# A change to a kernel

A Trainium2 kernel in raw Bass. Each change is traced through the code before it is run; then its result is given, and at the end why.

## The inputs

The reference program's inputs, by name, type and shape:

~~~text
L0_attn_hidden_states: float32 [8, 512, 128]
L0_attn_attention_mask: float32 [4, 128]
L0_attn_rel_embeddings: float32 [64, 128]
L0_attn_Wq: float32 [128, 128]
L0_attn_bq: float32 [128]
L0_attn_Wk: float32 [128, 128]
L0_attn_bk: float32 [128]
L0_attn_Wv: float32 [128, 128]
L0_attn_bv: float32 [128]
L0_attn_Wo: float32 [128, 128]
L0_attn_bo: float32 [128]
L0_attn_ln_scale: float32 [128]
L0_attn_ln_bias: float32 [128]
L0_ffn_weight: float32 [128, 128]
L1_attn_Wz_f: float32 [128, 128]
L1_attn_bz_f: float32 [128]
L1_attn_Wh_f: float32 [128, 128]
L1_attn_bh_f: float32 [128]
L1_attn_Wz_b: float32 [128, 128]
L1_attn_bz_b: float32 [128]
L1_attn_Wh_b: float32 [128, 128]
L1_attn_bh_b: float32 [128]
L1_attn_W_out: float32 [256, 128]
L1_attn_b_out: float32 [128]
L1_ffn_w_router: float32 [128, 8]
L1_ffn_wi: float32 [8, 128, 512]
L1_ffn_wo: float32 [8, 512, 128]
L2_attn_context: float32 [2, 256, 96]
L2_attn_Wq: float32 [128, 1024]
L2_attn_Wk: float32 [96, 1024]
L2_attn_Wv: float32 [96, 1024]
L2_attn_Wout: float32 [1024, 128]
L2_attn_bout: float32 [128]
L2_ffn_W_r: float32 [128, 128]
L2_ffn_W_k: float32 [128, 128]
L2_ffn_W_v: float32 [128, 128]
L2_ffn_mu_r: float32 [128]
L2_ffn_mu_k: float32 [128]
L3_attn_qkv_w: float32 [384, 128]
L3_attn_qkv_b: float32 [384]
L3_attn_kn_g: float32 [8]
L3_attn_kn_b: float32 [8]
L3_attn_vn_g: float32 [8]
L3_attn_vn_b: float32 [8]
L3_attn_temperature: float32 [16, 1, 1]
L3_attn_attn_bias: float32 [16, 8, 8]
L3_attn_p1_w: float32 [128, 128]
L3_attn_p1_b: float32 [128]
L3_attn_p2_w: float32 [128, 128]
L3_attn_p2_b: float32 [128]
L3_ffn_norm_g: float32 [128]
L3_ffn_norm_b: float32 [128]
L3_ffn_slot_g: float32 [128]
L3_ffn_slot_b: float32 [128]
L3_ffn_scale: float32 [1]
L3_ffn_slot_embeds: float32 [16, 64, 128]
L3_ffn_Wg: float32 [16, 128, 256]
L3_ffn_bg: float32 [16, 256]
L3_ffn_Wu: float32 [16, 128, 256]
L3_ffn_bu: float32 [16, 256]
L3_ffn_Wd: float32 [16, 256, 128]
L3_ffn_bd: float32 [16, 128]
~~~

## The kernel

This version passes the check below. Parts that the changes do not touch are left out, as marked.

~~~python
import numpy as np
from contextlib import ExitStack
import concourse.bass as bass
from concourse import mybir
F32 = mybir.dt.float32
F32R = mybir.dt.float32r
BF = mybir.dt.bfloat16
ACT = mybir.ActivationFunctionType
ALU = mybir.AluOpType
AX = mybir.AxisListType
NB, NT, NH = 8, 32, 16
SEQ = 512
NBH = NB * NH
SLOTS = 6
FRAME_D = (0, 576, 256, 832)
ROW_D = 4 * 128 + 64
ROW = ROW_D + FRAME_D[3] + 192
BACK_D = ROW_D - 64
BACK = BACK_D + FRAME_D[3] + 192
# ... lines 20 to 33 left out
def constants():
# ... lines 35 to 46 left out
    bc, bd = buckets(47, 48), buckets(17, 16)
# ... lines 48 to 59 left out
    c["rev"] = np.tile(np.arange(8, 0, -1).astype(np.float32)[None, :], (128, 1))
# ... lines 61 to 72 left out
    def wait_ge(self, sem, value):
        if value > self.seen.get(sem.name, 0):
            self.seen[sem.name] = value
            self.e.wait_ge(sem, value)
    def step(self, ins):
        self.n += 1
        ins.then_inc(self.own, 1)
    def settle(self):
        self.wait_ge(self.own, self.n)
class Arena:
    def __init__(self, nc, ar, at):
        self.nc, self.ar, self.at, self.top, self.n = nc, ar, at, 0, 0
# ... lines 85 to 90 left out
    def take(self, *dims, rows=128):
        n = int(np.prod(dims))
        ap = self.ar[0:rows, self.top:self.top + n]
        self.top += -(-n // 8) * 8
        assert self.top <= self.ar.shape[1], self.top
        return self.view(ap, dims)
# ... lines 97 to 105 left out
def bc(ap, shape):
    return ap.to_broadcast(shape)
# ... lines 108 to 113 left out
def mm(pe, out, lhsT, rhs, start, stop):
    return pe.e.matmul(out, lhsT, rhs, start=start, stop=stop)
# ... lines 116 to 119 left out
def act(ac, out, in_, func, bias=0.0, scale=1.0, accum=None):
    return ac.e.activation(out, in_, func, bias=bias, scale=scale, accum_out=accum)
def copy(ac, out, in_):
    return ac.e.activation(out, in_, ACT.Copy, bias=0.0, scale=1.0)
def ts(en, out, in0, s1, s2, op0, op1=None):
    if op1 is None:
        return en.e.tensor_scalar(out, in0, s1, None, op0)
    return en.e.tensor_scalar(out, in0, s1, s2, op0, op1)
def tt(en, out, in0, in1, op):
    return en.e.tensor_tensor(out, in0, in1, op)
def stt(dv, out, in0, s, in1, op0, op1):
    return dv.e.scalar_tensor_tensor(out, in0, s, in1, op0, op1)
def red(dv, out, in_, op):
    return dv.e.tensor_reduce(out, in_, AX.X, op)
def minus_max(dv, out, in_):
    return dv.e.tensor_reduce(out, in_, AX.X, ALU.max, negate=True)
def stats(dv, mv, st, src):
    n = src.shape[1]
    for i in range(n):
        dv.step(dv.e.bn_stats(st[:, i, :], src[:, i, :]))
# ... lines 140 to 142 left out
def newton(dv, y, v, tmp):
    dv.step(dv.e.reciprocal(y, tmp))
    dv.settle()
    dv.step(tt(dv, tmp, y, y, ALU.mult))
    dv.settle()
    dv.step(tt(dv, tmp, tmp, v, ALU.mult))
    dv.settle()
# ... lines 150 to 155 stand in the diff
        def sem(name):
            return ctx.enter_context(nc.semaphore(name))
        def sb(name, shape):
            return ctx.enter_context(nc.sbuf_tensor(name, shape, F32))
        X = sb("X", [128, NT, 128])
        xn_at = -(-nc.sbuf_base // 32) * 32
        XN = sb("XN", [128, NT, 128])
        xt_at = -(-nc.sbuf_base // 32) * 32
        XT = sb("XT", [128, NT * 128])
        ident192 = sb("ident", [128, 192])
        ident, halves_swapped = ident192[:, 0:128], ident192[:, 64:192]
        NMV, NY = sb("NMV", [128, NT, 2]), sb("NY", [128, NT])
        ar_at = -(-nc.sbuf_base // 32) * 32
        AR = sb("AR", [128, 40624])
        XNr = nc.alloc_sbuf_tensor_at("XNr", [128, NT, 128], F32R, offset=xn_at)
        XTr = nc.alloc_sbuf_tensor_at("XTr", [128, NT * 128], F32R, offset=xt_at)
        PS = ctx.enter_context(nc.psum_tensor("PS", [128, 8, 512], F32))
        scr = nc.dram_tensor("scr", [SLOTS, 128 * ROW], F32, kind="Internal").ap()
        qsc = nc.dram_tensor("qsc", [2 * QSZ], BF, kind="Internal").ap()
        pgd = nc.dram_tensor("pgd", [128, 3, 256], BF, kind="Internal").ap()
# ... lines 176 to 179 left out
        n_v, n_q, n_y, n_xd, n_xp, n_tr, n_xt = (sem("n_" + k) for k in ("v", "q", "y", "xd", "xp", "tr", "xt"))
        def norm_tiles(ar):
            return dict(st=ar.take(NT, 6), mv=ar.take(NT, 2), y=ar.take(NT), v=ar.take(NT), tmp=ar.take(NT))
        def norm_stats(dv, L, t, c, known):
            sl = slice(8 * c, 8 * c + 8)
# ... lines 185 to 188 left out
            ts(dv, t["v"][:, sl], mv[:, sl, 1], 1e-5, None, ALU.add).then_inc(n_v, 1)
        def norm_scale(dv, L, t, c, pool, known):
            sl = slice(8 * c, 8 * c + 8)
            mv = NMV if known else t["mv"]
            dv.wait_ge(n_v, 4 * L + c + 1)
            dv.wait_ge(n_q, 4 * L + c + 1)
            newton(dv, t["y"][:, sl], t["v"][:, sl], t["tmp"][:, sl]).then_inc(n_y, 1)
            dv.wait_ge(n_y, 4 * L + c + 1)
# ... lines 197 to 206 left out
        def norm_po(po, L, t, pool, known):
            mv = NMV if known else t["mv"]
            for c in range(4):
                po.wait_ge(n_y, 4 * L + c + 1)
# ... lines 211 to 213 left out
        def norm_root(ac, L, t, c):
            sl = slice(8 * c, 8 * c + 8)
# ... lines 216 to 220 left out
        def norm_xt1(ac, L, k, bank):
            ac.wait_ge(n_tr, 8 * L + k + 1)
            copy(ac, XT[:, k * 512:k * 512 + 512], PS[:, bank, :]).then_inc(n_xt, 1)
# ... lines 224 to 226 left out
        def norm_tr(pe, L, k, pooled, bank):
            pe.wait_ge(n_xd, 4 * L + k // 2 + 1)
# ... lines 229 to 238 left out
        A0 = Arena(nc, AR, ar_at)
        PTN = 6
        ptb = A0.take(PTN, 4, 512)
        wq, wk, wv, wo, sw = (A0.take(128) for _ in range(5))
        steps, window, bvt = A0.take(2, 128), A0.take(256), A0.take(128)
        colb, pat, mask16, far, gdif = A0.take(2), A0.take(3), A0.take(16), A0.take(2), A0.take(1)
# ... lines 245 to 253 left out
        XF = A0.take(3, 512)
        PARTS = [A0.take16(3, 512) for _ in range(3)]
# ... lines 256 to 266 left out
        PB = [A0.take(512) for _ in range(PBN)]
        TMP = A0.take(2, 4, 128)
        CT = A0.take(4, 4, 4, 8)
        RD = A0.take(4, 4)
        MX = A0.take(8)
        T1 = A0.take(4, 128)
        XR = A0.take(512)
# ... lines 274 to 286 stand in the diff
        pv_mm, os_c = sem("l0_pv"), sem("l0_os")
        m_mm, m_ac, m_dv, sp_a, sp_p = (sem("l0_" + k) for k in ("m_mm", "m_ac", "m_dv", "sp_a", "sp_p"))
        tn_v, tn_q, tn_n, t1_ok = (sem("l0_" + k) for k in ("tn_v", "tn_q", "tn_n", "t1"))
        qw = [sem(f"l0_qw{k}") for k in range(2)]
        opl = [sem(f"l0_opl{k}") for k in range(OPN)]
        opu = [sem(f"l0_opu{k}") for k in range(2)]
# ... lines 293 to 303 stand in the diff
            if 1 <= b < NB:
                uses += [(k, b - 1, 3 if k == "heads" else 0) for k in ("heads", "ct", "mo", "sw") if ENDS[k] == r]
            if 2 <= b < NB and r == ENDS["xt"]:
                uses.append(("xt", b - 2, 0))
            if b + 1 < NB:
                uses += [(k, b + 1, 0) for k, at in AHEAD.items() if r == at]
            if b < NB and r in HEADS:
                uses.append(("heads", b, HEADS.index(r)))
            return uses
        order = [(k, 0, 0) for k in ("q", "k", "far", "g0", "v")]
# ... lines 314 to 316 left out
        number, emptied, n_ac, n_dv = {}, [], 0, 0
        for i, use in enumerate(order):
# ... lines 319 to 329 left out
        def l0_pe(pe):
            pe.wait_ge(ld_id, 16)
            pe.wait_ge(ld_pos, 64)
            mm(pe, PS[0:64, 7, 0:128], relT, wk, True, True).then_inc(set_mm, 1)
            pe.wait_ge(set_dv, 1)
            mm(pe, PS[:, 6, 0:256], posk, oh[:, 0:256], True, True)
            mm(pe, PS[:, 6, 256:258], posk, oh[:, 256:258], True, True).then_inc(set_mm, 1)
# ... lines 337 to 341 left out
            def small_mm(use):
# ... lines 343 to 346 left out
                elif what == "far":
                    pe.wait_ge(*emptied[number["q", b, 0]])
                    pe.wait_ge(*emptied[number["k", b, 0]])
# ... lines 350 to 352 left out
                elif what == "g0":
                    pe.wait_ge(*emptied[number["k", b, 0]])
# ... lines 355 to 475 left out
        def l0_dv(dv):
# ... lines 477 to 510 left out
            def pattern(k):
# ... lines 512 to 514 left out
                if k < 2:
                    ts(dv, flat(OPU[k]), zero, pat[:, 2:3], None, ALU.add).then_inc(op_init, 1)
# ... lines 517 to 524 left out
            def v_out(b):
                dv.wait_ge(m_mm, number["v", b, 0] + 1)
                dv.wait_ge(po_init, VA_0)
                if b >= 2:
                    dv.wait_ge(pv_mm, 4 * (b - 1))
                tt(dv, VA[b % 2][:, :, :, 0:8], PS[:, B_M, :].rearrange("p (q h d) -> p q h d", q=4, h=16),
                   bc(bvt.rearrange("p (h d) -> p h d", h=16).unsqueeze(1), [128, 4, 16, 8]), ALU.add).then_inc(m_dv, 1)
# ... lines 532 to 552 left out
            def most(v):
# ... lines 554 to 557 left out
            def heads_out(b, g):
                ps = PS[:, B_M, :].rearrange("p (q h r) -> p q h r", q=4, h=4)
                dv.wait_ge(m_mm, number["heads", b, g] + 1)
# ... lines 561 to 563 left out
                if b and g == 0:
                    dv.wait_ge(m_mm, number["ct", b - 1, 0] + 1)
                tt(dv, CT[:, :, g, :, :], ps[:, :, :, 0:8], bc(RD.unsqueeze(3), [128, 4, 4, 8]), ALU.mult).then_inc(m_dv, 1)
            def tail(b, k):
                ps, xs = quarters(PS[:, B_M, :]), slice(b * 4, b * 4 + 4)
                if k == 0:
                    dv.wait_ge(m_mm, number["mo", b, 0] + 1)
# ... lines 571 to 578 stand in the diff
                    dv.settle()
                    if b:
                        dv.step(ts(dv, lv[:, 4:8], NMV[:, 4 * b - 4:4 * b, 1], 1e-5, None, ALU.add))
                    ts(dv, lv[:, 0:4], lmv[:, :, 1], 1e-7, None, ALU.add).then_inc(tn_v, 1)
                elif k == 2:
# ... lines 584 to 598 stand in the diff
                                     ALU.subtract, ALU.mult)
                        ins.then_inc(tn_n, 1)
                else:
                    dv.wait_ge(t1_ok, b + 1)
                    stats(dv, NMV[:, xs, :], nst4, X[:, xs, :])
# ... lines 604 to 607 left out
            for u in range(STEPS0 + 1):
# ... lines 609 to 614 left out
                if 0 <= u - 1 < 4 * NBH:
                    most(u - 1)
                if 1 <= b < NB:
                    if r == ENDS["heads"] + 1:
# ... lines 619 to 634 stand in the diff
            copy(ac, PGS[:, 0], PGF).then_inc(set_ac, 1)
            ac.wait_ge(set_dv, 5)
# ... lines 637 to 639 left out
            def xf_out(what, b):
                ps, k = PS[:, B_M, :], ("q", "k", "far", "g0").index(what)
                ac.wait_ge(m_mm, number[what, b, 0] + 1)
# ... lines 643 to 652 left out
            def split_ac(b, k, half):
                n = 64 if k == 2 else 128
                P, x, tmp = PARTS[k][0:n], XF[0:n, k, :], XR[0:n]
                if half == 0:
                    ac.wait_ge(*emptied[number[("q", "k", "far")[k], b, 0]])
# ... lines 658 to 660 left out
                else:
                    ac.wait_ge(sp_p, 6 * b + 2 * k + 1)
                    copy(ac, P[:, 1], tmp).then_inc(sp_a, 1)
# ... lines 664 to 668 left out
            def p_out(v):
                n, ib = divmod(v, 4)
                ac.wait_ge(t_mm, v + 1)
                if n >= PTN:
                    ac.wait_ge(pv_mm, (n - PTN) // 4 + 1)
                copy(ac, ptb[:, n % PTN, :, ib * 128:ib * 128 + 128], quarters(PS[:, 3 + v % 2, :])).then_inc(to_a, 1)
            def os_out(G):
                ac.wait_ge(pv_mm, G + 1)
                if G:
                    ac.wait_ge(m_mm, number["heads", (G - 1) // 4, (G - 1) % 4] + 1)
                copy(ac, OS, PS[:, B_PV, :]).then_inc(os_c, 1)
            def ct_out(b):
# ... lines 681 to 690 stand in the diff
            xf_out("q", 0)
            xf_out("k", 0)
            split_ac(0, 0, 0)
            norm_root(ac, 0, NT0, 1)
            xf_out("far", 0)
            split_ac(0, 0, 1)
            xf_out("g0", 0)
# ... lines 698 to 710 left out
            act(ac, sw, sw, ACT.Sign).then_inc(sgn, 1)
            for u in range(STEPS0 + 1):
# ... lines 713 to 725 left out
                if k == 0 and 0 <= G < 4 * NB:
                    os_out(G)
# ... lines 728 to 742 stand in the diff
                po.wait_ge(sp_a, 6 * b + 2 * k + 1 + half)
                po.wait_ge(sp_p, 6 * b + 2 * k + half)
                if half == 0:
                    if b >= 4:
                        po.wait_ge(m_mm, number["xt", b - 4, 0] + 1)
                    tt(po, tmp, x, P[:, 0], ALU.subtract).then_inc(sp_p, 1)
                else:
                    tt(po, P[:, 2], tmp, P[:, 1], ALU.subtract).then_inc(sp_p, 1)
            def corr(n, x):
                b, h = divmod(n, 16)
                step = G0A[b % 2][:, x, :, h:h + 1]
                po.wait_ge(*emptied[number["g0", b, 0]])
                if n >= 1:
                    po.wait_ge(g_o, 2 * (n - 1) + x + 1)
                tt(po, TMP[:, x], bc(steps[:, x].unsqueeze(1), [128, 4, 128]), bc(step, [128, 4, 128]), ALU.mult).then_inc(p_cr, 1)
            def own_band(n):
# ... lines 759 to 763 left out
                tt(po, W[:, 192:960].rearrange("p (f c) -> p f c", f=3), strided(C[:, 64:192], (128, 3), (1, 256)),
                   bc(window.unsqueeze(1), [128, 3, 256]), ALU.mult).then_inc(p_w, 1)
            def tail(b):
                xs = slice(b * 4, b * 4 + 4)
                po.wait_ge(tn_n, max(1, 2 * b))
                po.wait_ge(ld[0], 13 * 16)
                po.step(tt(po, T1, T1, bc(lnsc.unsqueeze(1), [128, 4, 128]), ALU.mult))
                po.settle()
                po.step(tt(po, T1, T1, bc(lnb.unsqueeze(1), [128, 4, 128]), ALU.add))
# ... lines 773 to 778 stand in the diff
                ts(po, XN[:, i, :], X[:, i, :], NT0["mv"][:, i, 0:1], NT0["y"][:, i:i + 1], ALU.subtract, ALU.mult).then_inc(n_xp, 1)
            norm7(0)
            for k in range(3):
                split(0, k, 0)
                norm7(k + 1)
# ... lines 784 to 790 left out
            for u in range(STEPS0 + 1):
# ... lines 792 to 797 left out
                if ib == 2 and n + 5 < NBH:
                    corr(n + 5, 0)
# ... lines 800 to 808 stand in the diff
            sp.e.dma_start(pgd, PGS).then_inc(pg_w, 16)
            sp.wait_ge(pg_w, 16)
            sp.wait_ge(po_init, PGO_0)
            for k, parts in enumerate(((0, 1, 2, 0, 1, 0), (0, 0, 0, 1, 1, 2))):
                for x, part in enumerate(parts):
                    src = bass.AP(pgd.tensor, part * 256 + k * 128, [[768, 8], [8 * 768, 16], [1, 128]])
                    sp.e.dma_start(PGO[8 * x:8 * x + 8, k], src).then_inc(pg_r, 16)
# ... lines 816 to 858 left out
            def read(n):
# ... lines 860 to 864 left out
                src = bass.AP(scr.tensor, n % SLOTS * 128 * ROW + 64, [[ROW - 1, 128], [1, BACK]])
                sp.e.dma_start(CD[n % 3], src).then_inc(rd[n % 3], 16)
# ... lines 867 to 877 left out
            for dst, name in ((lnsc, "l0_lnsc"), (lnb, "l0_lnb"), (bot, "l0_bot")):
                sp.e.dma_start(dst, a[name]).then_inc(ld[0], 16)
# ... lines 880 to 892 left out
        def after_l0(en):
            en.wait_ge(s_mm, 4 * NBH)
            en.wait_ge(m_mm, len(order))
            en.wait_ge(os_c, 4 * NB)
            en.wait_ge(m_ac, n_ac)
            en.wait_ge(m_dv, n_dv)
            en.wait_ge(tn_q, NB)
# ... lines 900 to 902 left out
            en.wait_ge(to_a, 4 * NBH)
            en.wait_ge(s_ex, 4 * NBH)
# ... lines 905 to 923 stand in the diff
        EO1 = A1.take(4, 8, 128)
        HT = [A1.take(4, 512) for _ in range(2)]
        HT += [quarters(AR[0:128, zg_at:zg_at + 2048])]
        DD = [A1.take(8, 64) for _ in range(5)]
        DR = [A1.rounded(f"DR{k}", 8, 64) for k in range(3)]
        xl1_at = A1.top
        XL1 = A1.rounded("XL1", NT, 128)
        XH1 = XTr[:, :].rearrange("p (a b) -> p a b", b=128)
        CTB = [quarters(t) for t in (*A_, Z_[0])]
        on_po, cx_dv, u_mm, a_ac, g_dv, gz_po, sc_dv, bo_po, so_mm, so_dv = (
            sem("l1_" + k) for k in ("ones", "c1x", "u_mm", "sig", "g_dv", "gz_po", "scan", "bout", "so_mm", "so_dv"))
        rt_mm, rt_dv = (sem("l1_rt_" + k) for k in ("mm", "dv"))
        xh_ac, xl_po, d_dv, di_mm, xin_ac = (sem("l1_" + k) for k in ("xh", "xl", "d", "di_mm", "xin"))
        up_mm, ge_ac, dn_mm, eo_dv = (sem("l1_" + k) for k in ("up_mm", "gelu", "dn_mm", "eo"))
        cd_dv, cd_po, ct_mm, cc_ac, cm_mm, cx1_dv = (sem("l1_" + k) for k in ("cd_dv", "cd_po", "ct_mm", "cc", "cm_mm", "cx"))
# ... lines 939 to 949 stand in the diff
            after_l0(sp)
            for dst, name in ((wi, "wi"), (wo2, "wo2")):
                sp.e.dma_start(dst, a[name]).then_inc(ld[1], 16)
            sp.wait_ge(di_mm, NT)
            for dst, name in ((wkT, "l2_wkT"), (wqT, "l2_wqT"), (wvT, "l2_wvT"), (wout2, "l2_wout"), (ctxT, "ctxT")):
                sp.e.dma_start(dst, a[name]).then_inc(ld_w2, 16)
        def l1_pe(pe, small_mm):
# ... lines 957 to 959 left out
            def tokens(b):
                pe.wait_ge(*(emptied[number["xt", b, 0]] if b < LAST else (m_ac, n_ac + 1)))
            def unit(u):
# ... lines 963 to 967 left out
                mm(pe, PS[:, 2 * u % 4, :], w1[2 * d], xb, True, True).then_inc(u_mm, 1)
                if u >= 2:
                    pe.wait_ge(g_dv, u - 1)
                mm(pe, PS[:, (2 * u + 1) % 4, :], w1[2 * d + 1], xb, True, True).then_inc(u_mm, 1)
            def scan_out(b):
# ... lines 973 to 976 left out
                for q in range(4):
                    sl = slice(q * 128, q * 128 + 128)
# ... lines 979 to 981 left out
            def trail():
                v1, v2 = (E.rearrange("p (b q) e -> p b q e", q=4) for E in (E1, E2))
                pe.wait_ge(rt_dv, 2)
                pe.wait_ge(on_po, 1)
                for k, v in enumerate((v1, v2)):
                    ov = PS[:, 7, 256 * k:256 * k + 256].rearrange("p (b q e) -> p b q e", q=4, e=8)
                    for q in range(4):
                        prev = [(v, j) for j in range(q)] + ([(v1, j) for j in range(4)] if k else [])
                        ins = mm(pe, ov[:, :, q, :], trile, v[:, :, q, :], True, not prev)
                        for x, (pv_, j) in enumerate(prev):
                            ins = mm(pe, ov[:, :, q, :], ones128, pv_[:, :, j, :], False, x == len(prev) - 1)
                ins.then_inc(rt_mm, 1)
            for u in range(16):
                unit(u)
                for what, b, g in (("heads", LAST, 3), ("ct", LAST, 0), ("mo", LAST, 0), ("sw", LAST, 0), ("xt", LAST - 1, 0)):
                    if u == END0[what]:
                        small_mm((what, b, g))
# ... lines 999 to 1006 stand in the diff
                if u == END0["tr7"]:
                    pe.wait_ge(xn_dv, NB)
                    pe.wait_ge(*emptied[number["xt", LAST - 1, 0]])
                    for q in range(4):
                        ins = tr(pe, PS[:, 7, q * 128:q * 128 + 128], XN[:, 4 * LAST + q, :])
                    ins.then_inc(m_mm, 1)
# ... lines 1013 to 1018 left out
            for g in range(8):
# ... lines 1020 to 1022 left out
                for q in range(4):
# ... lines 1024 to 1029 left out
                    mm(pe, ps, XL1[:, i, :], Df, False, q == 3).then_inc(di_mm, 1)
# ... lines 1031 to 1042 left out
            pe.wait_ge(rt_dv, 3)
# ... lines 1044 to 1073 left out
                        ins = tr(pe, PS[:, i % 2, c * 128:c * 128 + 128], Df[:, c * 128:c * 128 + 128])
                    ins.then_inc(ct_mm, 1)
# ... lines 1076 to 1122 stand in the diff
                dv.wait_ge(u_mm, 2 * u + 2)
                dv.wait_ge(a_ac, 3 * u + 3)
                stt(dv, G, PS[:, (2 * u + 1) % 4, :], c1x[:, 2 * d + 1:2 * d + 2], G, ALU.add, ALU.max).then_inc(g_dv, 1)
            def scan(u):
                rv = slice(None, None, -1) if u % 2 else slice(None)
                H = H_[u % 4]
# ... lines 1129 to 1132 left out
                dv.e.tensor_tensor_scan(H if not u % 2 else H[:, :], A_[u % 3][:, rv], G_[u % 3][:, rv], 0.0,
                                        ALU.mult, ALU.add).then_inc(sc_dv, 1)
            def scan_out(b):
                xs = slice(b * 4, b * 4 + 4)
                dv.wait_ge(so_mm, b + 1)
                dv.wait_ge(bo_po, b + 1)
                tt(dv, X[:, xs, :], X[:, xs, :], quarters(PS[:, 4 + b % 2, :]), ALU.add).then_inc(so_dv, 1)
            def normed(b):
                dv.settle()
# ... lines 1142 to 1178 stand in the diff
            for i in range(NT):
                if i >= 3:
                    dv.wait_ge(di_mm, i - 2)
                tt(dv, DR[i % 3], bc(iota.unsqueeze(1), [128, 8, 64]), bc(PRI[:, i, :].unsqueeze(2), [128, 8, 64]),
                   ALU.is_equal).then_inc(d_dv, 1)
            dv.wait_ge(a_ac, 49)
            dv.step(red(dv, s8, PROB, ALU.add))
# ... lines 1186 to 1188 left out
            tt(dv, PROB, PROB, col(s8), ALU.mult).then_inc(rt_dv, 1)
# ... lines 1190 to 1194 left out
            dv.wait_ge(rt_dv, 4)
            for u in range(NT + 5):
                i = u - 5
                if 0 <= i < NT:
                    dv.wait_ge(cm_mm, i + 1)
                    tt(dv, X[:, i, :], X[:, i, :], PS[:, 4 + i % 4, 0:128], ALU.add).then_inc(cx1_dv, 1)
                i = u
                if i < NT:
                    if i >= 5:
                        dv.wait_ge(ct_mm, i - 4)
# ... lines 1205 to 1211 stand in the diff
                d = u % 2
                p0, p1 = PS[:, 2 * u % 4, :], PS[:, (2 * u + 1) % 4, :]
# ... lines 1214 to 1217 left out
                act(ac, A_[u % 3], p0, ACT.Sigmoid, bias=c1x[:, 2 * d:2 * d + 1], scale=-1.0).then_inc(a_ac, 1)
                act(ac, Z_[u % 3], p0, ACT.Sigmoid, bias=c1[:, 2 * d:2 * d + 1]).then_inc(a_ac, 1)
                ac.wait_ge(u_mm, 2 * u + 2)
# ... lines 1221 to 1241 stand in the diff
                    copy(ac, XH1[:, i, :], XN[:, i, :]).then_inc(xh_ac, 1)
                if g:
# ... lines 1244 to 1255 left out
            for i in range(NT):
                ac.wait_ge(ct_mm, i + 1)
# ... lines 1258 to 1273 stand in the diff
                    tt(po, xb, xb, bc(bout.unsqueeze(1), [128, 4, 128]), ALU.add).then_inc(bo_po, 1)
            after_l0(po)
            for i in range(NT):
                po.wait_ge(xh_ac, i + 1)
                tt(po, XL1[:, i, :], XN[:, i, :], XH1[:, i, :].bitcast(F32), ALU.subtract).then_inc(xl_po, 1)
            po.wait_ge(rt_dv, 4)
            for i in range(NT):
                if i >= 5:
                    po.wait_ge(ct_mm, i - 4)
                for e in (1, 5):
                    ins = ts(po, DD[i % 5][:, e, :], iota, PRI[:, i, e:e + 1], PROB[:, i, e:e + 1], ALU.is_equal, ALU.mult)
                ins.then_inc(cd_po, 1)
# ... lines 1286 to 1292 left out
        MH = [A2.rounded(f"MH{k}", 8, 512) for k in range(2)]
        VW = [A2.rounded(f"VW{k}", 4, 8, 128) for k in range(2)]
# ... lines 1295 to 1297 left out
        A2.top = xl1_at
# ... lines 1299 to 1301 left out
        A2.top = base2
        GU = [A2.take(1024, rows=96) for _ in range(2)]
        NT2 = norm_tiles(A2)
        A2.top = base2
# ... lines 1306 to 1327 left out
        for use in order2:
# ... lines 1329 to 1338 left out
        def l2_pe(pe):
# ... lines 1340 to 1361 left out
            def scores(v):
                bh, q = divmod(v, 4)
                b, h = divmod(bh, 8)
                sl = slice((4 * b + q) * 128, (4 * b + q) * 128 + 128)
# ... lines 1366 to 1390 left out
            def misc(what, b):
# ... lines 1392 to 1399 left out
                for q in range(4):
                    sl = slice(q * 128, q * 128 + 128)
# ... lines 1402 to 1420 left out
        def l2_dv(dv):
# ... lines 1422 to 1432 left out
            for b in range(NB):
                sl = slice(b * 512, b * 512 + 512)
# ... lines 1435 to 1448 left out
            def o_out(b):
                xs = slice(b * 4, b * 4 + 4)
# ... lines 1451 to 1459 left out
            def lo(v):
                bh, q = divmod(v, 4)
                sl = slice(q * 128, q * 128 + 128)
# ... lines 1463 to 1471 left out
            def norm(v):
# ... lines 1473 to 1499 left out
        def l2_ac(ac):
# ... lines 1501 to 1505 left out
            for k in range(16):
                h = k // 2
                j, g = divmod(h, 2)
                dst = MH[0][:, h, :] if k % 2 == 0 else VW[0][:, j, 4 * g:4 * g + 4, :].rearrange("p h c -> p (h c)")
# ... lines 1510 to 1512 left out
            for b in range(NB):
                sl = slice(b * 512, b * 512 + 512)
# ... lines 1515 to 1552 left out
        def l2_po(po):
# ... lines 1554 to 1556 left out
            def norm(v):
# ... lines 1558 to 1560 left out
            for u in range(NV2 + 6):
# ... lines 1562 to 1569 left out
                for b in range(NB):
                    xs = slice(b * 4, b * 4 + 4)
# ... lines 1572 to 1601 left out
        A3.top = save3
# ... lines 1603 to 1614 left out
        A3.top = base3
        eo_at = A3.top
        EO = A3.take(8, NB, 128)
        A3.top = eo_at
# ... lines 1619 to 1626 left out
        A3.top = base3
# ... lines 1628 to 1632 left out
        A3.top = slt_at
# ... lines 1634 to 1668 left out
        def l3_pe(pe):
# ... lines 1670 to 1672 left out
            def front(what, b):
                n = cnt_pe[what, b] - 1
                ps = PS[:, f_bank[what, b], :]
                sl = slice(b * SEQ, b * SEQ + SEQ)
# ... lines 1677 to 1708 left out
            def scores(v):
                b, p = divmod(v, 8)
                sl, sp_ = slice(b * SEQ, b * SEQ + SEQ), slice(p * 128, p * 128 + 128)
# ... lines 1712 to 1752 left out
        def l3_dv(dv):
# ... lines 1754 to 1760 left out
            def front(what, b):
                k = b % 2
                xs, src = slice(b * 4, b * 4 + 4), XN[:, 4 * b:4 * b + 4, :]
# ... lines 1764 to 1818 left out
                elif what == "lo":
                    sl = slice(b * SEQ, b * SEQ + SEQ)
# ... lines 1821 to 1840 left out
                else:
                    x = int(what == "slo1")
                    sl = slice(x * 512, x * 512 + 512)
# ... lines 1844 to 1852 left out
            def lo(v):
                g, q = divmod(v, 4)
                sl = slice(q * 128, q * 128 + 128)
# ... lines 1856 to 1864 left out
            def norm(v):
# ... lines 1866 to 1880 left out
        def l3_ac(ac):
# ... lines 1882 to 1886 left out
            def front(what, b):
                sl = slice(b * SEQ, b * SEQ + SEQ)
# ... lines 1889 to 1948 left out
        def l3_po(po):
# ... lines 1950 to 1954 left out
            def front(what, b):
                xs, src = slice(b * 4, b * 4 + 4), XN[:, 4 * b:4 * b + 4, :]
# ... lines 1957 to 2094 left out
        def co_pe(pe):
            def scores(v):
                i, x = divmod(v, 2)
                sl, sx = slice(i * 128, i * 128 + 128), slice(x * 512, x * 512 + 512)
# ... lines 2099 to 2228 left out
        def run_ac(g):
            ac = Engine(g, own["ac"])
            for dst, name in ((wk, "l0_wk"), (bkt, "l0_bkt")):
                ac.e.dma_start(dst, a[name]).then_inc(ld_pos, 16)
            ac.e.dma_start(X[:, :, :], a["x"]).then_inc(ld_x, 16)
            ac.e.dma_start(wo, a["l0_wo"]).then_inc(ld[0], 16)
            l1_ac(ac, *l0_ac(ac))
# ... lines 2236 to 2240 left out
            ex_ac(ac)
            after_experts(ac)
# ... lines 2243 to 2249 stand in the diff
            l3_po(po)
            after_slots(po)
            ex_po(po)
        def run_sp(g):
            sp = Engine(g, own["sp"])
            sp.e.dma_start(ident192[:, :], a["ident"]).then_inc(ld_id, 16)
            for dst, name in ((relT, "relT"), (oh, "oh")):
                sp.e.dma_start(dst, a[name]).then_inc(ld_pos, 16)
            for dst, name in ((wq, "l0_wq"), (colb, "l0_cols"), (mask16, "mask16"), (pat, "pat"), (wv, "l0_wv"), (bvt, "l0_bvt"),
                              (steps, "steps"), (window, "window"), (sw, "l0_sw")):
                sp.e.dma_start(dst, a[name]).then_inc(ld[0], 16)
# ... lines 2261 to 2269 left out
            sp.e.dma_start(out, X[:, :, :]).then_inc(o_st, 16)
# ... lines 2271 to 2339 left out
~~~

## The check

Each version is built for the chip and then run in the instruction-level simulator with its race detector on. The run must end, and the outputs must be finite and agree with the reference within bounds. A version can fail by a data race, a semaphore race, a deadlock, NaN or inf, wrong values, a read of memory that it has not written, or a refusal by the build. The simulator fills memory that was never written with NaN and refuses most reads of bytes that still belong to an earlier tile.

## Change 1, to the kernel above

~~~diff
--- before.py
+++ after.py
@@ -150,6 +150,12 @@
     dv.step(ts(dv, tmp, tmp, -0.5, 1.5, ALU.mult, ALU.add))
     dv.settle()
     return tt(dv, y, y, tmp, ALU.mult)
+def newton3(dv, y, v, tmp):
+    dv.step(stt(dv, y, tmp, -0.5, tmp, ALU.mult, ALU.mult))
+    dv.settle()
+    dv.step(tt(dv, y, y, v, ALU.mult))
+    dv.settle()
+    return stt(dv, y, y, 1.5, tmp, ALU.add, ALU.mult)
 def program(nc, a, out):
     ctx = ExitStack()
     with ctx:
@@ -274,13 +280,14 @@
         CTT = flat(T1)
         nst4 = A0.take(4, 6)
         lst, lmv, ly, lv, ltmp = A0.take(4, 6), A0.take(4, 2), A0.take(8), A0.take(8), A0.take(8)
+        minus_half = A0.take(8)
         NT0 = dict(st=flat(PB[0].rearrange("p (a b) -> p a b", b=1))[:, 0:192].rearrange("p (a b) -> p a b", b=6),
                    mv=PB[1][:, 0:64].rearrange("p (a b) -> p a b", b=2),
                    y=PB[2][:, 0:32], v=PB[2][:, 64:96], tmp=PB[2][:, 128:160])
         B_PV, B_G, B_M = 5, 6, 7
         dv_init, po_init, op_init = sem("dv_init"), sem("po_init"), sem("op_init")
         PT_0, GG_0 = 1, 4
-        PGO_0, VA_0 = 1, 3
+        PGO_0, VA_0, HALF_0 = 1, 3, 4
         sgn, set_mm, set_dv, set_ac, sel_ok, pg_w, pg_r = (sem("set_" + k) for k in ("sgn", "mm", "dv", "ac", "sel", "pgw", "pgr"))
         s_mm, s_ad, s_mx, s_ex, t_mm, to_a = (sem("l0_" + k) for k in ("s_mm", "s_ad", "s_mx", "s_ex", "t_mm", "to_a"))
         g_mm, g_o, p_cr, p_w = (sem("l0_" + k) for k in ("g_mm", "g_o", "p_cr", "p_w"))
@@ -293,11 +300,12 @@
         wr = [sem(f"l0_wr{k}") for k in range(2)]
         rd = [sem(f"l0_rd{k}") for k in range(3)]
         STEPS0 = 4 * NBH + 14
-        AHEAD = {"q": 1, "k": 3, "far": 13, "g0": 15, "v": 35}
+        AHEAD = {"q": 1, "k": 3, "far": 13, "g0": 15, "v": 51}
         XF_OUT = {2: "q", 4: "k", 14: "far", 16: "g0"}
         SPLIT_AT = 5
         HEADS = (33, 47, 62)
-        ENDS = {"heads": 17, "ct": 19, "mo": 29, "sw": 31, "root": 34, "norm": 36, "sum": 38, "xt": 45, "last": 48}
+        ENDS = {"heads": 17, "ct": 19, "mo": 29, "stats": 32, "root": 34, "norm": 41, "tokens": 44, "sw": 45, "sum": 47, "xt": 49,
+                "last": 57}
         def small(u):
             b, r = divmod(u, 64)
             uses = []
@@ -571,8 +579,6 @@
                     dv.wait_ge(ld[0], 13 * 16)
                     tt(dv, T1, ps, bc(bot.unsqueeze(1), [128, 4, 128]), ALU.add).then_inc(m_dv, 1)
                 elif k == 1:
-                    dv.wait_ge(m_mm, number["sw", b, 0] + 1)
-                    tt(dv, X[:, xs, :], ps, X[:, xs, :], ALU.add).then_inc(m_dv, 1)
                     dv.wait_ge(*emptied[number["mo", b, 0]])
                     dv.settle()
                     stats(dv, lmv, lst, T1)
@@ -584,15 +590,20 @@
                     dv.wait_ge(tn_v, b + 1)
                     dv.wait_ge(tn_q, b + 1)
                     w = 8 if b else 4
-                    dv.step(newton(dv, ly[:, 0:w], lv[:, 0:w], ltmp[:, 0:w]))
+                    dv.step(newton3(dv, ly[:, 0:w], lv[:, 0:w], ltmp[:, 0:w]))
                     dv.settle()
                     for q in range(4):
                         ins = ts(dv, T1[:, q, :], T1[:, q, :], lmv[:, q, 0:1], ly[:, q:q + 1], ALU.subtract, ALU.mult)
                     ins.then_inc(tn_n, 1)
+                elif k == 3:
+                    dv.wait_ge(m_mm, number["sw", b, 0] + 1)
+                    tt(dv, X[:, xs, :], ps, X[:, xs, :], ALU.add).then_inc(m_dv, 1)
+                elif k == 5:
                     if b:
                         done = 6 * min(b + 3, NB)
                         dv.wait_ge(sp_p, done)
                         dv.wait_ge(sp_a, done)
+                        dv.settle()
                         dv.step(dv.e.tensor_copy(NY[:, 4 * b - 4:4 * b], ly[:, 4:8]))
                         for i in range(4 * b - 4, 4 * b):
                             ins = ts(dv, XR[:, i % 4 * 128:i % 4 * 128 + 128], X[:, i, :], NMV[:, i, 0:1], ly[:, 4 + i % 4:5 + i % 4],
@@ -619,16 +630,20 @@
                         heads_out(b - 1, 3)
                     if r == ENDS["mo"] + 1:
                         tail(b - 1, 0)
-                    if r == ENDS["sw"] + 1:
+                    if r == ENDS["stats"]:
                         tail(b - 1, 1)
                     if r == ENDS["norm"]:
                         tail(b - 1, 2)
+                    if r == ENDS["tokens"]:
+                        tail(b - 1, 5)
+                    if r == ENDS["sw"] + 1:
+                        tail(b - 1, 3)
                 if b + 1 < NB and r == AHEAD["v"] + 1:
                     v_out(b + 1)
                 if b < NB and r - 1 in HEADS:
                     heads_out(b, HEADS.index(r - 1))
                 if 1 <= b < NB and r == ENDS["last"]:
-                    tail(b - 1, 3)
+                    tail(b - 1, 4)
             return heads_out, tail
         def l0_ac(ac):
             ac.wait_ge(set_dv, 4)
@@ -681,10 +696,6 @@
                 ac.wait_ge(m_mm, number["ct", b, 0] + 1)
                 ac.wait_ge(t1_ok, b)
                 copy(ac, CTT, PS[:, B_M, :]).then_inc(m_ac, 1)
-            def root(b):
-                w = 8 if b else 4
-                ac.wait_ge(tn_v, b + 1)
-                act(ac, ltmp[:, 0:w], lv[:, 0:w], ACT.Sqrt).then_inc(tn_q, 1)
             def xt_out(b):
                 ac.wait_ge(m_mm, number["xt", b, 0] + 1)
                 copy(ac, XT[:, b * SEQ:b * SEQ + SEQ], PS[:, B_M, :]).then_inc(m_ac, 1)
@@ -728,15 +739,14 @@
                 if 1 <= b < NB:
                     if r == ENDS["ct"] + 1:
                         ct_out(b - 1)
-                    if r == ENDS["root"]:
-                        root(b - 1)
                     if b >= 2 and r == ENDS["xt"] + 1:
                         xt_out(b - 2)
-            return ct_out, root, xt_out
+            return ct_out, xt_out
         def l0_po(po):
             po.e.memset(PGO, 0.0).then_inc(po_init, 1)
             for k in range(2):
                 po.e.memset(VA[k], 1.0).then_inc(po_init, 1)
+            po.e.memset(minus_half, -0.5).then_inc(po_init, 1)
             def split(b, k, half):
                 n = 64 if k == 2 else 128
                 P, x, tmp = PARTS[k][0:n], XF[0:n, k, :], XR[0:n]
@@ -773,6 +783,11 @@
                 po.settle()
                 po.wait_ge(*emptied[number["sw", b, 0]])
                 tt(po, X[:, xs, :], X[:, xs, :], T1, ALU.add).then_inc(t1_ok, 1)
+            def root(b):
+                w = 8 if b else 4
+                po.wait_ge(po_init, HALF_0)
+                po.wait_ge(tn_v, b + 1)
+                tt(po, ltmp[:, 0:w], lv[:, 0:w], minus_half[:, 0:w], ALU.pow).then_inc(tn_q, 1)
             def norm7(c):
                 po.wait_ge(n_y, c + 1)
                 i = 8 * c + 7
@@ -800,9 +815,11 @@
                 k, late = divmod(r - SPLIT_AT - 2, 3)
                 if b + 1 < NB and 0 <= k < 6 and late == 0:
                     split(b + 1, k // 2, k % 2)
+                if 1 <= b < NB and r == ENDS["root"]:
+                    root(b - 1)
                 if 1 <= b < NB and r == ENDS["sum"]:
                     tail(b - 1)
-            return tail
+            return root, tail
         def l0_sp(sp):
             sp.wait_ge(set_dv, 6)
             sp.wait_ge(set_ac, 2)
@@ -905,19 +922,20 @@
             en.wait_ge(pv_mm, 4 * NB)
         A1 = Arena(nc, AR, ar_at)
         names1 = ["wz_f", "wh_f", "wz_b", "wh_b"]
+        H_, A_ = [A1.take(512) for _ in range(4)], [A1.take(512) for _ in range(3)]
+        PRI, PROB = A1.take(NT, 8), A1.take(NT, 8)
+        assert 2 * 2048 <= A1.top
         w1 = [A1.take(128) for _ in names1]
         c1, c1x = A1.take(4), A1.take(4)
         wout, bout = A1.take(2, 128), A1.take(128)
         router, trile, iota, rev = A1.take(8), A1.take(128), A1.take(64), A1.take(8)
-        ones128 = A1.take(128)
-        PRI, PROB = A1.take(NT, 8), A1.take(NT, 8)
-        v7, tmp7 = A1.take(4), A1.take(4)
+        assert A1.top <= 4 * 2048 and 4 * NB % 2 == 0 and PTN == 6
+        ones128, v7, tmp7 = A1.take(128), A1.take(4), A1.take(4)
         L, L2, E1, E2, W_ = (A1.take(NT, 8) for _ in range(5))
         m8, s8 = A1.take(NT), A1.take(NT)
-        A_, (Z0, *ZG) = [A1.take(512) for _ in range(3)], [A1.take(512) for _ in range(6)]
+        Z0, *ZG = [A1.take(512) for _ in range(6)]
         Z_, G_ = [Z0, *ZG[:2]], ZG[2:]
         zg_at = A1.top - 5 * 512
-        H_ = [A1.take(512) for _ in range(4)]
         assert A1.top <= PTN * 2048
         wi, wo2 = A1.take(8, 512), A1.take(8, 4, 128)
         XIN = A1.take(8, 8, 64)
@@ -939,11 +957,11 @@
         xn_dv = sem("l1_xn")
         NL1 = 11 * 16
         LAST = NB - 1
-        END0 = {"heads": 0, "ct": 1, "mo": 2, "sw": 3, "root": 4, "norm": 5, "sum": 6, "xt": 6, "last": 7, "root7": 8, "norm7": 9,
-                "tr7": 10}
-        ROUTER = {1: (0, 4), 2: (4, 8), 3: (8, 12), 4: (12, 16), 5: (16, 20), 7: (20, 24), 9: (24, 28), 12: (28, 32)}
+        END0 = {"heads": 0, "ct": 1, "mo": 2, "stats": 3, "sw": 4, "root": 4, "norm": 5, "sum": 6, "xt": 8, "last": 8, "root7": 9,
+                "norm7": 10, "tr7": 11}
+        ROUTER = {5: (0, 4), 6: (4, 8), 7: (8, 12), 8: (12, 16), 9: (16, 20), 10: (20, 24), 11: (24, 28), 13: (28, 32)}
         def l1_sp(sp):
-            sp.wait_ge(pv_mm, 4 * NB)
+            sp.wait_ge(pv_mm, 4 * NB - 1)
             for dst, name in [*zip(w1, names1), (c1, "l1_cols"), (wout, "l1_wout"), (bout, "l1_bout"), (router, "router"),
                               (trile, "trile"), (iota, "iota"), (rev, "rev")]:
                 sp.e.dma_start(dst, a[name]).then_inc(ld[1], 16)
@@ -999,8 +1017,8 @@
                 if u in ROUTER:
                     tokens((ROUTER[u][1] - 1) // 4)
                     for i in range(*ROUTER[u]):
-                        ins = mm(pe, PS[:, 6, i * 8:i * 8 + 8], XT[:, i * 128:i * 128 + 128], router, True, True)
-                    if ROUTER[u][1] == NT:
+                        ins = mm(pe, PS[:, 7 if i >= 4 * LAST else 6, i * 8:i * 8 + 8], XT[:, i * 128:i * 128 + 128], router, True, True)
+                    if ROUTER[u][1] >= NT - 4:
                         ins.then_inc(rt_mm, 1)
                 if u % 2 and u >= 3:
                     scan_out(u // 2 - 1)
@@ -1076,47 +1094,50 @@
         def l1_dv(dv, heads_out, tail):
             full = [128, NT, 8]
             col = lambda v: bc(v.unsqueeze(2), full)
-            revb = bc(rev.unsqueeze(1), full)
             dv.wait_ge(ld[1], NL1)
             dv.wait_ge(pv_mm, 4 * NB)
             for k in range(4):
                 ts(dv, c1x[:, k:k + 1], c1[:, k:k + 1], 1.0 if k % 2 else -1.0, 0.5 if k % 2 else 0.0, ALU.mult, ALU.add).then_inc(cx_dv, 1)
-            def first_max(dst, src):
+            def first_max(dst, src, sl):
+                w, m = W_[:, sl], m8[:, sl]
+                most = bc(m.unsqueeze(2), list(w.shape))
                 dv.settle()
-                dv.step(red(dv, m8, src, ALU.max))
+                dv.step(red(dv, m, src, ALU.max))
                 dv.settle()
-                dv.step(tt(dv, W_, src, col(m8), ALU.is_equal))
+                dv.step(tt(dv, w, src, most, ALU.is_equal))
                 dv.settle()
-                dv.step(tt(dv, W_, W_, revb, ALU.mult))
+                dv.step(tt(dv, w, w, bc(rev.unsqueeze(1), list(w.shape)), ALU.mult))
                 dv.settle()
-                dv.step(red(dv, m8, W_, ALU.max))
+                dv.step(red(dv, m, w, ALU.max))
                 dv.settle()
-                return tt(dv, dst, W_, col(m8), ALU.is_equal)
-            def route(k):
+                return tt(dv, dst, w, most, ALU.is_equal)
+            def route(k, sl):
+                l, m = L[:, sl], m8[:, sl]
                 if k == 0:
-                    dv.wait_ge(rt_mm, 1)
-                    dv.step(dv.e.tensor_copy(L.rearrange("p a b -> p (a b)"), PS[:, 6, 0:256]))
+                    dv.wait_ge(rt_mm, 1 if sl.start == 0 else 2)
                     dv.settle()
-                    dv.step(red(dv, m8, L, ALU.max))
+                    dv.step(dv.e.tensor_copy(l.rearrange("p a b -> p (a b)"), PS[:, 7 if sl.start else 6, 8 * sl.start:8 * sl.stop]))
                     dv.settle()
-                    tt(dv, PROB, L, col(m8), ALU.subtract).then_inc(rt_dv, 1)
-                elif k == 3:
-                    dv.wait_ge(rt_dv, 1)
-                    dv.step(first_max(E1, L))
-                elif k == 4:
+                    dv.step(red(dv, m, l, ALU.max))
                     dv.settle()
-                    dv.step(stt(dv, L2, E1, -3.0e38, L, ALU.mult, ALU.add))
-                    first_max(E2, L2).then_inc(rt_dv, 1)
-                elif k == 8:
-                    dv.wait_ge(rt_mm, 2)
-                    dv.wait_ge(rt_dv, 2)
-                    ps = PS[:, 7, :].rearrange("p (k n e) -> p k n e", k=2, e=8)
-                    dv.step(tt(dv, E1, E1, ps[:, 0], ALU.mult))
-                    dv.step(tt(dv, E2, E2, ps[:, 1], ALU.mult))
+                    dv.step(tt(dv, PROB[:, sl], l, bc(m.unsqueeze(2), list(l.shape)), ALU.subtract))
+                elif k == 1:
+                    dv.step(first_max(E1[:, sl], l, sl))
+                else:
                     dv.settle()
-                    dv.step(tt(dv, PRI, E1, E2, ALU.max))
-                    dv.settle()
-                    ts(dv, PRI, PRI, -1.0, None, ALU.add).then_inc(rt_dv, 1)
+                    dv.step(stt(dv, L2[:, sl], E1[:, sl], -3.0e38, l, ALU.mult, ALU.add))
+                    first_max(E2[:, sl], L2[:, sl], sl).then_inc(rt_dv, 1)
+            def counted():
+                dv.wait_ge(rt_mm, 3)
+                dv.wait_ge(rt_dv, 2)
+                dv.settle()
+                ps = PS[:, 7, :].rearrange("p (k n e) -> p k n e", k=2, e=8)
+                dv.step(tt(dv, E1, E1, ps[:, 0], ALU.mult))
+                dv.step(tt(dv, E2, E2, ps[:, 1], ALU.mult))
+                dv.settle()
+                dv.step(tt(dv, PRI, E1, E2, ALU.max))
+                dv.settle()
+                ts(dv, PRI, PRI, -1.0, None, ALU.add).then_inc(rt_dv, 1)
             def gate(u):
                 d, G = u % 2, G_[u % 3]
                 dv.wait_ge(cx_dv, 4)
@@ -1142,37 +1163,40 @@
                 for i in range(4 * b, 4 * b + 4):
                     ins = ts(dv, XN[:, i, :], X[:, i, :], NMV[:, i, 0:1], NY[:, i:i + 1], ALU.subtract, ALU.mult)
                 ins.then_inc(xn_dv, 1)
-            ROUTE = {13: (0,), 14: (3,), 15: (4,)}
+            first, last = slice(0, NT - 4), slice(NT - 4, NT)
+            ROUTE = {12: ((0, first),), 13: ((1, first),), 14: ((2, first),), 15: ((0, last), (1, last), (2, last))}
             for u in range(16):
                 gate(u)
                 if u:
                     scan(u - 1)
                 if u % 2 and u >= 3:
                     scan_out(u // 2 - 1)
-                for k in ROUTE.get(u, ()):
-                    route(k)
+                for k, sl in ROUTE.get(u, ()):
+                    route(k, sl)
                 if u < LAST:
                     normed(u)
                 if u == END0["heads"]:
                     heads_out(LAST, 3)
                 if u == END0["mo"]:
                     tail(LAST, 0)
-                if u == END0["sw"]:
+                if u == END0["stats"]:
                     tail(LAST, 1)
                 if u == END0["norm"]:
                     tail(LAST, 2)
+                    tail(LAST, 3)
+                    tail(LAST, 5)
                 if u == END0["last"]:
-                    tail(LAST, 3)
+                    tail(LAST, 4)
                     dv.settle()
                     ts(dv, v7, NMV[:, 4 * LAST:NT, 1], 1e-5, None, ALU.add).then_inc(tn_v, 1)
                 if u == END0["norm7"]:
                     dv.wait_ge(tn_v, NB + 1)
                     dv.wait_ge(tn_q, NB + 1)
-                    dv.step(newton(dv, NY[:, 4 * LAST:NT], v7, tmp7))
+                    dv.step(newton3(dv, NY[:, 4 * LAST:NT], v7, tmp7))
                     dv.settle()
                     normed(LAST)
             scan(15)
-            route(8)
+            counted()
             scan_out(7)
             after_l0(dv)
             dv.wait_ge(rt_dv, 3)
@@ -1205,7 +1229,7 @@
                     for e in (0, 2, 3, 4, 6, 7):
                         ins = ts(dv, DD[i % 5][:, e, :], iota, PRI[:, i, e:e + 1], PROB[:, i, e:e + 1], ALU.is_equal, ALU.mult)
                     ins.then_inc(cd_dv, 1)
-        def l1_ac(ac, ct_out, root, xt_out):
+        def l1_ac(ac, ct_out, xt_out):
             ac.wait_ge(ld[1], NL1)
             ac.wait_ge(cx_dv, 4)
             for u in range(16):
@@ -1221,21 +1245,16 @@
                 act(ac, G_[u % 3], p1, ACT.Sigmoid, bias=c1[:, 2 * d + 1:2 * d + 2]).then_inc(a_ac, 1)
                 if u == END0["ct"]:
                     ct_out(LAST)
-                if u == END0["root"]:
-                    root(LAST)
                 if u == END0["xt"]:
                     xt_out(LAST - 1)
-                if u == END0["root7"]:
-                    ac.wait_ge(tn_v, NB + 1)
-                    act(ac, tmp7, v7, ACT.Sqrt).then_inc(tn_q, 1)
                 if u == END0["tr7"]:
                     ac.wait_ge(m_mm, len(order) + 1)
                     copy(ac, XT[:, LAST * SEQ:NB * SEQ], PS[:, 7, :]).then_inc(m_ac, 1)
             after_l0(ac)
-            ac.wait_ge(rt_dv, 1)
+            ac.wait_ge(rt_dv, 2)
             act(ac, PROB, PROB, ACT.Exp).then_inc(a_ac, 1)
             ac.wait_ge(u_mm, 32)
-            ac.wait_ge(rt_mm, 1)
+            ac.wait_ge(rt_mm, 2)
             ac.wait_ge(xn_dv, NB)
             for g in range(8):
                 for i in range(4 * g, 4 * g + 4):
@@ -1258,16 +1277,22 @@
                 if i >= 4:
                     ac.wait_ge(cm_mm, i - 3)
                 copy(ac, CTB[i % 4], quarters(PS[:, i % 2, :])).then_inc(cc_ac, 1)
-        def l1_po(po, tail):
+        def l1_po(po, root, tail):
             po.wait_ge(pv_mm, 4 * NB)
             po.e.memset(ones128, 1.0).then_inc(on_po, 1)
             po.wait_ge(ld[1], NL1)
+            half7 = minus_half[:, 0:4]
             for u in range(16):
                 po.wait_ge(g_dv, u + 1)
                 po.wait_ge(a_ac, 3 * u + 3)
                 tt(po, G_[u % 3], G_[u % 3], Z_[u % 3], ALU.mult).then_inc(gz_po, 1)
+                if u == END0["root"]:
+                    root(LAST)
                 if u == END0["sum"]:
                     tail(LAST)
+                if u == END0["root7"]:
+                    po.wait_ge(tn_v, NB + 1)
+                    tt(po, tmp7, v7, half7, ALU.pow).then_inc(tn_q, 1)
                 if u % 2:
                     xb = X[:, u // 2 * 4:u // 2 * 4 + 4, :]
                     po.wait_ge(xn_dv, u // 2 + 1)
@@ -2243,7 +2268,7 @@
             co_ac(ac)
         def run_po(g):
             po = Engine(g, own["po"])
-            l1_po(po, l0_po(po))
+            l1_po(po, *l0_po(po))
             after_l1(po)
             l2_po(po)
             after_l2(po)
~~~

### Trace

1. Diff in order.
   - `newton3` is new, with two `stt` and one `tt`.
   - `minus_half = A0.take(8)`, `HALF_0 = 4`; `v` moves to r=51; `ENDS` is re-timed.
   - Layer 0 DVE: the `sw` add leaves `tail(1)` for `tail(3)`, the token part becomes `tail(5)`, and stats become `tail(4)`.
   - The `Sqrt` root leaves ScalarE; GpSimd does `ALU.pow` into `ltmp` and `tmp7`.
   - `A1`: `H_, A_, PRI, PROB` come first, then the weights. `l1_sp` waits for `4 * NB - 1`.
   - Router: new `ROUTER`; tiles 28 to 31 go to bank 7; `rt_mm` now counts 1, 2, 3.
   - `route(k, sl)` works on slices and `counted()` replaces `route(8)`. ScalarE waits for `rt_dv` 2 and `rt_mm` 2. Argument lists change.

2. `newton3` arithmetic. With tmp = v^-0.5: y = (tmp·-0.5)·tmp, then y·v, then (y+1.5)·tmp = tmp(1.5 - 0.5·v·tmp²). That is the Newton step for 1/sqrt(v). A `settle` stands between each producer and reader, and the caller's `dv.step(newton3(...))` is followed by `dv.settle()`. The Trainium skill's VectorE page says a same-engine read after write is not safe without a wait; these waits supply it.

3. `minus_half`: who writes it before `root` reads? `po_init` rises at PGO (1), VA (2, 3) and `minus_half` (4). `root` waits for `HALF_0` = 4, so the memset has completed. Both pow operands are `[128, w]` fp32 in SBUF, so no PSUM operand reaches GpSimd. The Trainium skill does not say whether GpSimd's `tensor_tensor` takes pow; this stays a residual risk.

4. Does layer 1 overwrite `minus_half` before the read at u=9? `A1` in floats: 2048+1536+512 = 4096, w1 to 4608, c1/c1x to 4624, wout/bout to 5008, router to rev to 5216, ones128/v7/tmp7 to 5360, five maps to 6640, m8/s8 to 6704, Z0/ZG to 9776. wi and wo2 reach 17968. On the printed takes of `A0`, `minus_half` lies above 12288+640+688+1536+2304+1536 = 18992, since PB has at least three tiles. The early loads wi/wo2 miss it. The later tiles above 17968 are filled after `xn_dv` reaches `NB`, or by GpSimd after its loop, where printed. `xn_dv` 8 follows `tn_q` 9, which `root7` itself raises. All moved sizes are multiples of 8, so 9776 and `xl1_at` are the old values.

5. The weaker `sp.wait_ge(pv_mm, 4 * NB - 1)`: are the loaded bytes free? A ptb slot is 2048 floats. Weights take 4096 to 5216, slot 2. Group 31 holds n=124..127, slots 4, 5, 0, 1. Slot 2's last user is n=122 and slot 3's is n=123, both in group 30, finished at `pv_mm` = 31. No later n maps to slot 2. `ones128` at 5216 is still written after `pv_mm` 32. `A_`, Z and G are written behind `cx_dv` 4, which DVE raises after `pv_mm` 32. The early load is sound.

6. Bank 7 sequence in layer 0 (r): heads3 17, ct 19, mo 29, heads0 33, sw 45, heads1 47, xt 49, v 51, heads2 62, with q/k/far/g0 at 1, 3, 13, 15. DVE's `m_dv` order: 18, 30, 34, 46 (`tail 3`), 48, 52, 63. That matches heads3, mo, heads0, sw, heads1, v, heads2. ScalarE's: 2, 4, 14, 16, 20, 50. The counts in `emptied` keep their meaning.

7. `tn_n` and X. `tail(2)` at r=41 raises it to 2b for b≥1 (1 for b=0); `tail(5)` at r=44 makes it 2b+1. GpSimd `tail(b)` waits for `max(1, 2 * b)`, so T1 is ready. Its X add waits for `emptied[number["sw", b, 0]]`, now DVE at r=46, and GpSimd runs at r=47. `tail(4)` at 57 waits for `t1_ok`. XR in `tail(5)`: `sp_p`/`sp_a` cover blocks through b+1 of the current step, whose splits end near r=23. The next split to reuse XR waits for `number["xt", b - 4, 0]`, which has run at r=49 of the block before.

8. `ltmp` and `lv`: `tn_v` b+1 comes after the previous `newton3` was settled, so GpSimd's overwrite of `ltmp` is ordered. DVE rewrites `lv` only after `tn_q` of the earlier root. The removed ScalarE root carried only `tn_v`, which GpSimd keeps.

9. Layer 1 by hand, looking for a cycle.
   - u=3: DVE `tail(1)` raises `tn_v` to 8.
   - u=4: GpSimd passes `g_dv` 5, raises `gz_po` to 5, then root gives `tn_q` 8. PE issues sw.
   - u=5: DVE scan(4) needs `gz_po` 5, then tails 2, 3, 5 need `tn_q` 8 and sw; all come from u=4.
   - u=6: GpSimd tail. DVE `normed(6)` finds NY[24:28] written at u=5.
   - u=8: `tail(4)` needs `t1_ok` 8 from u=6; xt runs on PE and ScalarE.
   - u=9: `root7`. u=10: `normed(7)`. u=11: tr7 and the copy to XT.
   - u=13: last router, behind `m_ac` `n_ac + 1`.
   Every wait points at an earlier step, or at work issued earlier in the same step.

10. Router banks. `rt_mm` rises at u=11 (end 28) and u=13 (end 32), then in `trail` to 3. DVE reads bank 6 columns 0:224 after 1; PE then writes bank 7, not 6. Could PE at u=13 hit ScalarE's read of bank 7? `tokens(7)` waits for that copy's `m_ac`. DVE reads 224:256 after `rt_mm` 2, and `trail`, which covers those columns, waits for `rt_dv` 2, raised only after the last slice. The router matmuls do not accumulate, so the bank-wide bit clear described on the Trainium skill's PSUM page costs nothing.

11. Slices. `route(2, ·)` raises `rt_dv` once each: 1, then 2; PRI 3, PROB 4, as the later waits expect. The PROB subtract is a step, settled before either E2 increment, so `rt_dv` 2 covers ScalarE's Exp. XH1 overwrites XT after `rt_mm` 2, when all router reads have ended. `counted` waits for `rt_mm` 3 before changing E1/E2.

12. Names: `l0_ac` returns two closures and `l1_ac` takes two; `l0_po` returns root and tail, and `run_po` unpacks them. `END0` has every key indexed. Whether omitted lines use `revb`, or place layer 2's early weights on the moved tiles, is not shown.

13. Weighing: no fault was found. The riskiest new access is the weight DMA into ptb slot 2 before the last PV group ends; `sp.wait_ge(pv_mm, 4 * NB - 1)` with slots 4, 5, 0, 1 for group 31 closes it. The remaining doubt is GpSimd's pow and unseen lines. The forecast is a pass.

Verdict before the run: it passes the check (chance of passing: 80 in 100).

### Result

The version passed the check. It also gave the right result on a Trainium2 chip.

## Why change 1 passed

A near version failed with a data race:

~~~text
PsumBankConflict: PSUM bank conflict (core 0): DVE READ(PS) and the earlier PE WRITE(PS) both use PSUM bank 6, partitions 0-31, and nothing orders them: the earlier instruction is PE instruction #6183 and engine DVE is only synchronized with PE instructions through #6177.
Prior Instruction I-7943 :  PE Matmult out=[dt.float32@PS_set+3320:[[4096, 128], [1, 8]]] in=[dt.float32@AR_set+5008:[[40624, 128], [1, 8]], dt.float32@XT_set+3968:[[4096, 128], [1, 128]]] start_tensor_calc=True stop_tensor_calc=True tile_size=(128, 128) tile_position=(0, 0)  update:S[l1_rt_mm]++1
[cut]
~~~

From that version to this one:

~~~diff
--- before.py
+++ after.py
@@ -1018,5 +1018,5 @@
                     tokens((ROUTER[u][1] - 1) // 4)
                     for i in range(*ROUTER[u]):
-                        ins = mm(pe, PS[:, 6, i * 8:i * 8 + 8], XT[:, i * 128:i * 128 + 128], router, True, True)
+                        ins = mm(pe, PS[:, 7 if i >= 4 * LAST else 6, i * 8:i * 8 + 8], XT[:, i * 128:i * 128 + 128], router, True, True)
                     if ROUTER[u][1] >= NT - 4:
                         ins.then_inc(rt_mm, 1)
@@ -1117,5 +1117,5 @@
                     dv.wait_ge(rt_mm, 1 if sl.start == 0 else 2)
                     dv.settle()
-                    dv.step(dv.e.tensor_copy(l.rearrange("p a b -> p (a b)"), PS[:, 6, 8 * sl.start:8 * sl.stop]))
+                    dv.step(dv.e.tensor_copy(l.rearrange("p a b -> p (a b)"), PS[:, 7 if sl.start else 6, 8 * sl.start:8 * sl.stop]))
                     dv.settle()
                     dv.step(red(dv, m, l, ALU.max))
~~~

The change splits the router result into two reads. VectorE copies tiles 0 to 27 after `rt_mm` 1, raised by the router matmuls at u=11, and PE writes tiles 28 to 31 at u=13. No wait holds PE back until the first copy has ended. What keeps this right is `PS[:, 7 if i >= 4 * LAST else 6, ...]` with the matching choice in `tensor_copy`: the late matmuls go to bank 7.

The near version used bank 6 for both. Its message names a PE write at `PS_set+3320`; 3320 - 3072 = 248 = 31·8, so this is tile 31, the matmul that increments `l1_rt_mm`. The VectorE read is not named, but is likely the first slice's copy, because the second waits for `rt_mm` 2, which that write raises. Columns 0:224 and 248:256 do not overlap. The deciding rule is in the Trainium skill's PSUM page and the message: two engines may not use one bank and 32-partition quadrant at once, whatever the address.

Before the change, the router matmuls raised `rt_mm` only at `ROUTER[u][1] == NT`, so one read followed all the writes. In bank 7, `tokens(7)` waits for ScalarE's copy, the last slice waits for `rt_mm` 2, and `trail` waits for `rt_dv` 2.

The trace in hindsight. The forecast was right, and step 10 decided it: "PE then writes bank 7, not 6" is what the near version lacked. Step 13 ranked the weight DMA as riskiest; its reason also holds, since n=124 to 127 use slots 4, 5, 0, 1 and the weights end at 5216, below 6144. The message's `AR_set+5008` agrees with step 4's router offset. Step 9 used scan's `gz_po` wait, and step 4 the size of `take16`; both stand in left-out lines. The result settles the doubts on GpSimd's pow, on `revb` and on the unseen lines for this run; the chip's right result supports pow there too.

To carry over. When one PSUM result is split so that part is read while matmuls still fill the rest, check the bank and quadrant of the read against every matmul not yet ordered before it; disjoint columns do not protect.
